# A change to a kernel

A Trainium2 kernel in raw Bass for eight cores. Each change is traced through the code before it is run; then its result is given, and at the end why.

## The inputs

From the reference program:

~~~python
kernel_name = 'mk_sandwich_d1_jaxref_1024_da26eb'
def setup_inputs(seed: int = 0):
    np.random.seed(seed)
    _w = jnp.asarray
    def _L0_attn_setup():
        import jax, jax.numpy as jnp
        import numpy as np
        import math
        EMB = 1024
        HEADS = 16
        W_STD = 0.02
        key = jax.random.key(seed)
        kx, kk, kq, kv, ku = jax.random.split(key, 5)
        b, t, e = (2, 2048, EMB)
        x = jax.random.normal(kx, (b, t, e), dtype=jnp.float32)
        Wk = jax.random.normal(kk, (e, e), dtype=jnp.float32) * W_STD
        Wq = jax.random.normal(kq, (e, e), dtype=jnp.float32) * W_STD
        lim = 1.0 / math.sqrt(e)
        Wv = jax.random.uniform(kv, (e, e), dtype=jnp.float32, minval=-lim, maxval=lim)
        Wu = jax.random.uniform(ku, (e, e), dtype=jnp.float32, minval=-lim, maxval=lim)
        bu = jnp.zeros((e,), dtype=jnp.float32)
        return {'x': x, 'Wk': Wk, 'Wq': Wq, 'Wv': Wv, 'Wu': Wu, 'bu': bu}
    _L0_attn_in = _L0_attn_setup()
    def _L0_ffn_setup():
        import jax, jax.numpy as jnp
        import numpy as np
        R = 64
        key = jax.random.key(seed)
        k1, k2, k3 = jax.random.split(key, 3)
        B, S, D_IN, D_OUT = (8, 4096, 1024, 1024)
        x = jax.random.normal(k1, (B, S, D_IN), dtype=jnp.float32)
        weight = jax.random.normal(k2, (D_OUT, D_IN), dtype=jnp.float32) * (1.0 / np.sqrt(D_IN))
        disha = jax.random.normal(k3, (R, D_OUT), dtype=jnp.float32) * 0.01
        return {'x': x, 'weight': weight, 'disha': disha}
    _L0_ffn_in = _L0_ffn_setup()
    _d = {
        "L0_attn_x": _L0_attn_in["x"],
        "L0_attn_Wk": _L0_attn_in["Wk"],
        "L0_attn_Wq": _L0_attn_in["Wq"],
        "L0_attn_Wv": _L0_attn_in["Wv"],
        "L0_attn_Wu": _L0_attn_in["Wu"],
        "L0_attn_bu": _L0_attn_in["bu"],
        "L0_ffn_weight": _L0_ffn_in["weight"],
        "L0_ffn_disha": _L0_ffn_in["disha"],
    }
    _x0 = _d["L0_attn_x"]
    _d["L0_attn_x"] = jax.random.normal(jax.random.fold_in(jax.random.key(seed), 1), (16, 2048, 1024), dtype=_x0.dtype)
    del _x0
    return _d
~~~

## The kernel

This version passes the check below. Parts that the changes do not touch are left out, as marked.

~~~python
import contextlib
import numpy as np
import ml_dtypes
import concourse.bass as bass
import concourse.mybir as mybir
from concourse.bass_utils import run_bass_kernel_spmd
F32 = mybir.dt.float32
BF16 = mybir.dt.bfloat16
AF = mybir.ActivationFunctionType
ALU = mybir.AluOpType
NB = 2
T = 2048
D = 1024
NTC = 16
NDC = 8
NFC = 8
NW = 4
NUN = NB * NW * NFC
NST = 16
NG = NUN * NST
NGL = NG - NFC * NST
NIT = NB * NTC
QR = 10
EPS = 1e-5
SCALE = 0.125
class Chain:
    def __init__(self, eng, sem):
        self.eng, self.sem, self.n = eng, sem, 0
    def tick(self, inst):
        inst.then_inc(self.sem, 1)
        self.n += 1
    def wait(self):
        self.eng.wait_ge(self.sem, self.n)
class Timetable:
    def __init__(self):
        self.order = []
        self.at = {}
        self.fill = [[] for _ in range(NG)]
        self.head = [[] for _ in range(4)]
# ... lines 40 to 43 left out
        for n in range(NG // 8 - 1):
            if n % 2 or 8 * n >= NGL:
                self.due.append((8 * n + 10, [("A", n)]))
        for tc in range(NTC):
            self.due.append((self.ln_step(tc) + 12, [("L", tc, 0), ("L", tc, 1)]))
        self.due.sort()
        for c in range(4):
            self.head[c] = [("K", 0, 0, c)]
            if c < 2:
                self.head[c] += [("Q", 0, c, 0)]
            self.head[c] += [("V", 0, 0, 2 * c), ("V", 0, 0, 2 * c + 1)]
            for g in self.head[c]:
                self.enter(g)
        for b in range(NB):
            for w in range(NW):
                self.window(b, w)
        n0 = NIT - 2
        self.tail = [("A", NG // 8 - 1), ("Y", n0, 0), ("Y", n0, 1), ("Y", n0 + 1, 0),
                     ("Y", n0 + 1, 1)]
        for g in self.tail:
            self.enter(g)
        self.services()
    def enter(self, g):
        self.at[g] = len(self.order)
        self.order.append(g)
    @staticmethod
    def step(s):
        if s < NGL:
            u, st = divmod(s, NST)
            return u, st // 8, st % 8
        sub, k = divmod(s - NGL, NST * NFC // 2)
        return NUN - NFC + k // 8, sub, k % 8
    @staticmethod
    def parts(g):
        if g[0] == "gap":
            return g[1]
        if g[0] == "K":
            return NDC - g[2]
        if g[0] == "Q":
            return g[3] + 1
        if g[0] == "A":
            return 2 if 8 * g[1] >= NGL else 4
        if g[0] in ("X", "L"):
            return 4
        return 16 if g[0] == "V" else 8
    @staticmethod
    def weight(g):
        return {"V": 0.5, "X": 0.28, "L": 0.28, "A": 0.28}.get(g[0], 1.0)
    def lay(self, groups, s0, s1):
        def attempt(rate):
            t, ends, due, out = float(s0), list(self.ends), list(self.due), []
            todo = list(groups)
            while todo or (due and due[0][0] < s1):
                if due and due[0][0] <= t:
                    now = due.pop(0)[1]
                elif todo:
                    now = [todo.pop(0)]
                else:
                    t = max(t, due[0][0])
                    continue
                for g in now:
                    if g[0] == "gap":
                        t += g[1]
                        continue
                    t = max(t, ends[-2] + 2)
                    n = self.parts(g)
                    took = max(n * self.weight(g) / rate, 1.0)
                    run = {}
                    for i in range(n):
                        run.setdefault(int(t + i * took / n), []).append(i)
                    out.append((g, run))
                    t += took
                    ends = [ends[-1], max(run)]
            return t, ends, due, out
        lo, hi = 0.5, 40.0
        for _ in range(30):
            mid = (lo + hi) / 2
            if attempt(mid)[0] > s1:
                lo = mid
            else:
                hi = mid
        _, self.ends, self.due, out = attempt(hi)
        for g, run in out:
            self.enter(g)
            for s, i in run.items():
                self.fill[s].append((g, i[0], i[-1] + 1))
            self.done[g] = max(run)
    @staticmethod
    def ln_step(tc):
        return NFC * NST * (1 + tc // 7) + 4 + 18 * (tc % 7)
    def window(self, b, w):
        wi = b * NW + w
        s0 = wi * NFC * NST
        y = [[("Y", (wi - 1) * 4 + t, h) for h in range(2)] for t in range(4)]
        x = [[("X", (wi - 1) * 4 + t, h) for h in range(2)] for t in range(4)]
        f = [[("F", (wi - 1) * 4 + t, h) for h in range(2)] for t in range(4)]
        if w == 0:
            late = [y[0], y[1] + x[0], f[0], y[2] + x[1], f[1], y[3] + x[2], f[2] + x[3],
                    [("gap", 2)] + f[3]]
            for fc in range(NFC):
                g = [("Q", b, 1, 0)] if b and fc == 0 else []
                if fc < 7:
                    g += [("K", b, fc + 1, q) for q in range(4)]
                    g += [("Q", b, 0, fc + 1), ("Q", b, 1, fc + 1)]
                p = fc // 2 + 1
                if p < 4:
                    g += [("V", b, p, 4 * (fc % 2) + i) for i in range(4)]
                if wi:
                    g += late[fc]
                lead = 5 if wi == 0 and fc == 0 else 0
                self.lay(g, s0 + fc * NST + lead, s0 + (fc + 1) * NST - 1)
        elif w < 3:
            q = [("Q", b, w + 1, fc) for fc in range(NFC)]
            self.due += [(s0 + 16 * fc - 15, [q[fc]]) for fc in range(2, NFC)]
            self.due.sort()
            self.lay([q[0], q[1]], s0, s0 + 14)
            gap = ("gap", 2)
            self.lay([*y[0], *y[1], gap, *x[0], gap, *f[0], *y[2], *x[1], gap, *f[1], *y[3], *x[2],
                      gap, *f[2], *x[3], gap, *f[3]], s0 + 15, s0 + 127)
        elif b + 1 < NB:
            gap = ("gap", 2)
            self.lay([], s0, s0 + 14)
            self.lay([*y[0], *y[1], *x[0], gap, *f[0], *y[2], *x[1], gap, *f[1], *y[3], *x[2], gap,
                      *f[2]], s0 + 15, s0 + 94)
            self.lay([*x[3]] + [("K", b + 1, 0, i) for i in range(4)] + [*f[3], ("Q", b + 1, 0, 0)]
                     + [("V", b + 1, 0, i) for i in range(8)], s0 + 94, s0 + 126)
        else:
            gap = ("gap", 2)
            n = NIT - 4
            self.lay([], s0, s0 + 14)
            yl, xl, fl = [[[(k, n + i, h) for h in range(2)] for i in range(2)] for k in "YXF"]
            self.lay([*y[0], *y[1], gap, *x[0], gap, *f[0], *y[2], *x[1], gap, *f[1], *y[3]],
                     s0 + 15, s0 + 73)
            self.lay([*x[2], gap, *f[2], *yl[0], *x[3], gap, *f[3], *yl[1], *xl[0], gap,
                      *fl[0], ("gap", 4), *xl[1], gap, *fl[1]], s0 + 74, s0 + 126)
    def services(self):
        self.dve = [[] for _ in range(NG + len(self.tail) + 1)]
# ... lines 181 to 187 left out
        def put(s, it):
            self.sp[s].append(it)
        def drain(s, upto=None, most=1):
            while chain and (most > 0 or upto in chain):
# ... lines 192 to 194 left out
                if it[0] in ("Lb", "Yb", "Ye", "Fb"):
                    self.pool[s].append(("rs", it[0], it[1]))
                if it[0] == "Fd":
                    put(min(s + 1, max(s, NG)), ("out", it[1]))
                    if it[1] + 2 < NIT:
                        put(min(s + 5, max(s, NG)), ("xo", it[1] + 2))
                elif it[0] == "Lc":
                    if it[1] + 1 < NTC:
                        put(s + 1, ("xl", it[1] + 1))
        def after(g, s):
            if g[0] == "V":
                self.dve[s].append(("ev", g))
                if g[3] == 7 and (g[2] + 2 < 4 or g[1] + 1 < NB):
                    nb, np_ = (g[1], g[2] + 2) if g[2] + 2 < 4 else (g[1] + 1, g[2] - 2)
                    self.pool[s].append(("wv", nb, np_))
            elif g[0] == "K":
                self.dve[s].append(("ev", g))
                if g[3] == 3:
                    nb, nf = (g[1], g[2] + 2) if g[2] + 2 < 8 else (g[1] + 1, g[2] - 6)
                    if nb < NB:
                        self.pool[s].append(("wk", nb, nf))
                        mask.append((s + 6, ("mk", nb, nf)))
            elif g[0] == "Q":
                self.dve[s].append(("ev", g))
                if g[2]:
                    i = self.wq_order.index((g[1], 0 if g[2] == 1 else g[2], g[3])) + 2
                    if i < len(self.wq_order):
                        self.pool[s].append(("wq", i))
                        mask.append((s + 6, ("mq", i)))
            elif g[0] == "Y":
                drain(s, ("Yc", g[1] - 1), 0)
                self.dve[s].append(("ev", g))
                chain.extend([("Ya", g[1])] if g[2] == 0 else
                             [(i, g[1]) for i in ("Yb", "Yc", "Yd", "Ye", "Yf")])
                if g[2] == 1:
                    if (g[1] + 2) // 4 == g[1] // 4 and g[1] + 2 < NIT - 2:
                        put(s + 1 if s < NG else s, ("ao", g[1] + 2))
            elif g[0] == "A":
                self.dve[s].append(("ev", g))
                u, sub, _ = self.step(8 * g[1])
                if not (8 * g[1] >= NGL and sub):
                    put(s + 1 if s < NG else s, ("ob", g[1]))
                if u % NFC == NFC - 1 and not (8 * g[1] >= NGL and sub):
                    n = u // NFC * 4 + (2 * sub if 8 * g[1] >= NGL else 0)
                    put(s + 3 if s < NG else s, ("ao", n))
                    put(s + 3 if s < NG else s, ("ao", n + 1))
            elif g[0] == "X":
                self.dve[s].append(("ev", g))
            elif g[0] == "L":
                self.dve[s].append(("ev", g))
                if g[2] == 1:
                    put(s + 1, ("ls", g[1]))
            else:
                drain(s, ("Fd", g[1] - 1), 0)
                self.dve[s].append(("ev", g))
                chain.extend([("Fa", g[1])] if g[2] == 0 else
                             [("Fb", g[1]), ("Fc", g[1]), ("Fd", g[1])])
        mask = [(0, ("mk", 0, 1)), (0, ("mq", 1)), (7, ("mk", 0, 2)), (7, ("mq", 2))]
        room = 0.0
        self.pool[0] = [("wk", 0, 2), ("wq", 2), ("wv", 0, 2)]
        for s in range(NG):
            u, st = divmod(s, NST)
            wi, fc = divmod(u, NFC)
            k = s - wi * NFC * NST
            if st % 8 == 7:
                self.dve[s].append(("norm", s // 8))
            if 8 <= s < 72 and s % 4 == 0:
                self.pool[s].append(("wu" if s < 40 else "wf", (s - 8) // 4 % 8))
            if wi == 0 and fc == 7 and st < 8:
                chain.append(("weff", st))
            if wi == 1 and k == 0:
                self.sp[s].append(("xo", 0))
                self.sp[s].append(("xo", 1))
# ... lines 268 to 292 left out
        self.rs_at = {}
        for items in self.pool:
            for it in items:
                if it[0] == "rs":
                    self.rs_at[(it[1], it[2])] = len(self.rs_at)
def build_nc():
    tt = Timetable()
    nc = bass.Bass("TRN2", target_bir_lowering=False)
    x_d = nc.dram_tensor("x", [NB, T, D], F32, kind="ExternalInput").ap()
    w_d = {k: nc.dram_tensor(k, [D, D], F32, kind="ExternalInput").ap()
           for k in ("wk", "wq", "wu", "wf")}
    w_d["wv"] = nc.dram_tensor("wv", [512, 2048], F32, kind="ExternalInput").ap()
    bu_d = nc.dram_tensor("bu", [1, D], F32, kind="ExternalInput").ap()
    disha_d = nc.dram_tensor("disha", [64, D], F32, kind="ExternalInput").ap()
    mku_d = nc.dram_tensor("mku", [128, 128], BF16, kind="ExternalInput").ap()
    mkl_d = nc.dram_tensor("mkl", [128, 128], BF16, kind="ExternalInput").ap()
    ln_d = nc.dram_tensor("ln_b", [T, D], BF16).ap()
    o_d = nc.dram_tensor("o_b", [2, D, 512], BF16).ap()
    out_d = nc.dram_tensor("out", [NB, T, D], F32, kind="ExternalOutput").ap()
    es = contextlib.ExitStack()
    def sb(name, shape, dt):
        return es.enter_context(nc.sbuf_tensor(name, shape, dt))
    def pst(name, n):
        return es.enter_context(nc.psum_tensor(name, [128, n], F32))
    def sem(name):
        return es.enter_context(nc.semaphore(name))
    kfm = sb("kfm", [128, NFC * T], BF16)
    vp = sb("vp", [128, NTC * 16 * 65], BF16)
    lnxt = sb("lnxt", [128, NDC * T], BF16)
    qf = sb("qf", [128, QR * 512], BF16)
    wut = sb("wut", [128, NDC * D], BF16)
    wft = sb("wft", [128, NDC * D], BF16)
    wkb = [sb(f"wkb{j}", [128, D], BF16) for j in range(2)]
    wqb = [sb(f"wqb{j}", [128, D], BF16) for j in range(2)]
    wvb = [sb(f"wvb{j}", [128, NDC * 256], BF16) for j in range(2)]
    pt = [sb(f"pt{j}", [128, 1024], BF16) for j in range(4)]
    ob = [sb(f"ob{j}", [128, 512], BF16) for j in range(2)]
    aot = [sb(f"aot{j}", [128, D], BF16) for j in range(2)]
    xt = [sb(f"xt{j}", [128, D], F32) for j in range(3)]
    yt = sb("yt", [128, D], F32)
    xt.append(yt)
    obt = [sb(f"obt{j}", [128, 512], BF16) for j in range(2)]
    lnt = sb("lnt", [128, D], BF16)
    ft = sb("ft", [128, D], F32)
    lnb = [sb(f"lnb{j}", [128, D], BF16) for j in range(3)]
    lnx2 = sb("lnx2", [128, D], BF16)
    bub = sb("bub", [128, D], F32)
    mku = sb("mku_s", [128, 128], BF16)
    mkl = sb("mkl_s", [128, 128], BF16)
# ... lines 342 to 344 left out
    def fam(pfx):
        t = sb(pfx, [128, 2 * 18], F32)
        return [dict(st=t[:, 18 * j:18 * j + 12], mv=t[:, 18 * j + 12:18 * j + 14],
                     mean=t[:, 18 * j + 12:18 * j + 13], var=t[:, 18 * j + 13:18 * j + 14],
                     rstd=t[:, 18 * j + 14:18 * j + 15], nb=t[:, 18 * j + 15:18 * j + 16],
                     ve=t[:, 18 * j + 16:18 * j + 17], nm=t[:, 18 * j + 17:18 * j + 18])
                for j in range(2)]
    fam1, famy, famx, famf = fam("fa"), fam("fy"), fam("fx"), fam("ff")
    psS = [pst("psS0", 1024), pst("psS1", 1024)]
    psO = [pst("psO0", 512), pst("psO1", 512)]
    psF = [pst("psF0", 512), pst("psF1", 512)]
    lnp = [lnb[0], lnb[1], lnb[2], lnx2]
    d2 = aot[0]
    ld_mask, ld_bu, ld_disha = sem("ld_mask"), sem("ld_bu"), sem("ld_disha")
    ld_wk = [sem(f"ld_wk{j}") for j in range(2)]
    ld_wq = [sem(f"ld_wq{j}") for j in range(2)]
    ld_wv = [sem(f"ld_wv{j}") for j in range(2)]
    ld_wu, ld_wf = sem("ld_wu"), sem("ld_wf")
    m_wk, m_wq, d2_rdy, weff = sem("m_wk"), sem("m_wq"), sem("d2_rdy"), sem("weff")
    ld_x = [sem(f"ld_x{j}") for j in range(4)]
    ln1_st, ln1a, ln1b = sem("ln1_st"), sem("ln1a"), sem("ln1b")
    idn_v, tr_mm, tr_ev = sem("idn_v"), sem("tr_mm"), sem("tr_ev")
    st_ln = sem("st_ln")
    ln_ld1 = sem("ln_ld1")
    ones_v = sem("ones_v")
    s_mm, p_exp, av_mm, nrm = sem("s_mm"), sem("p_exp"), sem("av_mm"), sem("nrm")
    f_mm, f_ev = sem("f_mm"), sem("f_ev")
    st_ob = [sem(f"st_ob{j}") for j in range(2)]
    ld_ao = [sem(f"ld_ao{j}") for j in range(2)]
    t_x, t_xe, t_f = sem("t_x"), sem("t_xe"), sem("t_f")
    ln2_b, o_rdy = sem("ln2_b"), sem("o_rdy")
# ... lines 376 to 380 left out
    def sync_program(e):
        def lnx_dst(tc):
            return lnxt[:].rearrange("p (dc t) -> p dc t", dc=NDC)[:, :, tc * 128:(tc + 1) * 128]
# ... lines 384 to 395 left out
        for s in range(NG + len(tt.tail) + 1):
            for it in tt.sp[s]:
                if it[0] == "ao":
# ... lines 399 to 402 left out
                    if n >= 2:
                        e.wait_ge(f_mm, tt.at[("Y", n - 2, 1)] + 1)
                    done = 64 * (wi + 1) if wi < NB * NW - 1 else 64 * (wi + 1 + t // 2)
                    e.wait_ge(st_ob[0], done)
# ... lines 407 to 410 left out
                elif it[0] == "ob":
# ... lines 412 to 415 left out
                    q0, nq = (2 * sub, 2) if 8 * n >= NGL else (0, 4)
                    e.wait_ge(f_ev, tt.at[("A", n)] + 1)
                    if fc == 0 and wi >= 2:
                        e.wait_ge(f_mm, tt.at[("Y", (wi - 2) * 4 + 3, 1)] + 1)
                    e.dma_start(o_d[wi % 2, fc * 128:(fc + 1) * 128, q0 * 128:(q0 + nq) * 128],
                                obt[k % 2][:, 0:nq * 128]).then_inc(st_ob[k % 2], 16)
# ... lines 422 to 426 left out
                elif it[0] == "ls":
                    tc = it[1]
                    e.wait_ge(f_ev, tt.at[("L", tc, 1)] + 1)
                    e.dma_start(ln_d[tc * 128:(tc + 1) * 128, :], lnt[:]).then_inc(st_ln, 16)
                elif it[0] == "xo":
                    n = it[1]
                    if n < 2:
                        e.wait_ge(ln1a, NTC)
                    else:
                        e.wait_ge(st_out[n % 2], 16 * (n // 2))
                    e.dma_start(xt[n % 2][:], x_d[n // NTC, (n % NTC) * 128:(n % NTC + 1) * 128, :]
                                ).then_inc(ld_x[n % 2], 16)
                elif it[0] == "xl":
                    tc = it[1]
                    if tc == 0:
                        e.wait_ge(ln1a, NTC)
                    else:
                        e.wait_ge(ln1b, tc)
                    e.dma_start(xt[2][:], x_d[1, tc * 128:(tc + 1) * 128, :]).then_inc(ld_x[2], 16)
                else:
                    tc = it[1]
                    e.wait_ge(st_ln, 16 * (tc + 1))
                    if tc == 0:
                        e.wait_ge(f_mm, tt.at[("Q", 0, 3, 7)] + 1)
                    e.dma_start(lnx_dst(tc), ln_d[tc * 128:(tc + 1) * 128, :]
                                .rearrange("p (dc t) -> p dc t", dc=NDC)).then_inc(ln_ld1, 16)
        for j in range(2):
            e.wait_ge(st_out[j], 16 * NIT // 2)
    def pe_program(e):
        def s_step(s):
# ... lines 457 to 459 left out
            if u == 0 and sub == 0:
                e.wait_ge(f_ev, max(tt.at[("Q", 0, 0, 0)], tt.at[("K", 0, 0, (2 * j + 1) // 4)]) + 1)
            elif sub == 0 and j == 0:
                e.wait_ge(f_ev, max(tt.at[("Q", b, w, fc)], tt.at[("K", b, fc, 3)]) + 1)
            if s >= 2:
                e.wait_ge(p_exp, s - 1)
# ... lines 466 to 475 left out
        def av_step(s):
            u, sub, j = tt.step(s)
            b, w, fc = u // 32, (u // 8) % 4, u % 8
            n = s // 8
            ps, p = psO[n % 2], pt[s % 4]
            if s == 0:
                e.wait_ge(ones_v, 1)
            if j == 0 and n >= 2:
                e.wait_ge(nrm, n - 1)
            if u == 0 and sub == 0:
                e.wait_ge(f_ev, tt.at[("V", 0, 0, j)] + 1)
            elif sub == 0 and j == 0 and w == 0 and fc % 2 == 0:
                e.wait_ge(f_ev, tt.at[("V", b, fc // 2, 7)] + 1)
            e.wait_ge(p_exp, s + 1)
            for i in range(2):
                kc = 2 * j + i
                for h in range(2):
                    for qb in range(2):
                        v0 = (kc * 16 + fc * 2 + h) * 65
                        c0 = (h * 2 + qb) * 66
                        m = e.matmul(ps[:, c0:c0 + 65],
                                     p[:, h * 512 + i * 256 + qb * 128:
                                       h * 512 + i * 256 + (qb + 1) * 128],
                                     vp[:, v0:v0 + 65],
                                     start=(kc == 0 and h == 0 and qb == 0), stop=(kc == NTC - 1),
                                     skip_group_check=True)
            m.then_inc(av_mm, 1)
        def ln_wait(b, c):
            if b == 0:
                e.wait_ge(tr_ev, 8 * (c + 1))
            else:
                e.wait_ge(ln_ld1, 64 * (c + 1))
        def group(g, lo, hi):
            gi = tt.at[g]
            ps = psF[gi % 2]
            if lo == 0 and gi >= 2:
                e.wait_ge(f_ev, gi - 1)
            if g[0] == "K":
                _, b, fc, q = g
                if lo == 0:
                    e.wait_ge(m_wk, b * NFC + fc + 1)
                    if fc == 0:
                        ln_wait(b, q)
                for i in range(lo, hi):
                    dc = fc + i
# ... lines 521 to 523 left out
            elif g[0] == "Q":
                _, b, w, fc = g
                qi = tt.wq_order.index((b, 0 if w == 1 else w, fc))
                if lo == 0:
                    e.wait_ge(m_wq, qi + 1)
                    if fc == 0 and w < 2:
                        ln_wait(b, w)
                for i in range(lo, hi):
                    m = e.matmul(ps[:, :], wqb[qi % 2][:, i * 128:(i + 1) * 128],
                                 lnxt[:, i * T + w * 512:i * T + (w + 1) * 512],
                                 start=(i == 0), stop=(i == fc))
            elif g[0] == "V":
                _, b, p, tp = g
                if lo == 0:
                    e.wait_ge(ld_wv[p % 2], 16 * (b * 2 + p // 2 + 1))
                    if p == 0:
                        ln_wait(b, tp // 2)
                for i in range(lo, hi):
                    k, dc = divmod(i, NDC)
                    t0 = dc * T + (2 * tp + k) * 128
                    m = e.matmul(ps[:, k * 256:(k + 1) * 256], lnxt[:, t0:t0 + 128],
                                 wvb[p % 2][:, dc * 256:(dc + 1) * 256],
                                 start=(i == 0), stop=(dc == NDC - 1), skip_group_check=True)
            elif g[0] == "A":
                n = g[1]
                u, sub, _ = tt.step(8 * n)
                q0 = 2 * sub if 8 * n >= NGL else 0
                e.wait_ge(nrm, n + 1)
                for i in range(lo, hi):
                    m = e.matmul(ps[:, i * 128:(i + 1) * 128],
                                 ob[u % 2][:, (q0 + i) * 128:(q0 + i + 1) * 128], idn[:],
                                 start=(i == 0), stop=True, skip_group_check=True)
            elif g[0] in ("X", "L"):
                _, n, half = g
                src = lnb[2] if g[0] == "X" else lnb[n % 2]
                if lo == 0:
                    e.wait_ge(ln2_b if g[0] == "X" else ln1b, n + 1)
                for i in range(lo, hi):
                    dc = 4 * half + i
                    m = e.matmul(ps[:, i * 128:(i + 1) * 128], src[:, dc * 128:(dc + 1) * 128],
                                 idn[:], start=(i == 0), stop=True, skip_group_check=True)
            elif g[0] == "Y":
                _, n, half = g
                src, q0 = aot[n % 2], 0
                if n >= NIT - 2:
                    src, q0 = wvb[0], (n % 2) * D
                    if lo == 0:
                        e.wait_ge(f_ev, tt.at[("A", NG // 8 - 1)] + 1)
                elif lo == 0:
                    e.wait_ge(ld_ao[n % 2], 16 * (n // 2 + 1))
                    e.wait_ge(ld_wu, 128)
                for i in range(lo, hi):
                    m = e.matmul(ps[:, :], src[:, q0 + i * 128:q0 + (i + 1) * 128],
                                 wut[:, i * D + half * 512:i * D + (half + 1) * 512],
                                 start=(i == 0), stop=(i == NDC - 1))
            else:
                _, n, half = g
                if lo == 0:
                    e.wait_ge(f_ev, tt.at[("X", n, 1)] + 1)
                    e.wait_ge(weff, 8)
                for i in range(lo, hi):
# ... lines 585 to 587 left out
            if hi == tt.parts(g):
                m.then_inc(f_mm, 1)
        def turn(tc):
            for h in range(2):
# ... lines 592 to 606 left out
        for i, g in enumerate(first):
# ... lines 608 to 610 left out
            if i in (4, 8):
                s_step(i // 2 - 2)
                s_step(i // 2 - 1)
        e.wait_ge(tr_ev, 2 * NTC)
        def paired(s):
            return s // (NFC * NST) % NW == 0
# ... lines 617 to 651 left out
    def act_program(e):
        def normalise(tc):
            e.wait_ge(ln1_st, tc + 1)
            if tc >= 4:
                e.wait_ge(tr_mm, 2 * (tc - 3))
            f = fam1[tc % 2]
            e.activation(lnp[tc % 4][:], xt[tc % 4][:], AF.Identity, bias=f["nb"],
                         scale=f["rstd"]).then_inc(ln1a, 1)
        def turned(tc):
            for h in range(2):
                e.wait_ge(tr_mm, 2 * tc + h + 1)
                dst = lnxt[:].rearrange("p (dc t) -> p dc t", dc=NDC)
                e.activation(dst[:, 4 * h:4 * h + 4, tc * 128:(tc + 1) * 128],
                             psO[h][:, :].rearrange("p (dc t) -> p dc t", dc=4), AF.Copy
                             ).then_inc(tr_ev, 1)
        def exp(s):
            e.wait_ge(s_mm, s + 1)
            if s >= 4:
                e.wait_ge(av_mm, s - 3)
            e.activation(pt[s % 4][:, :], psS[s % 2][:, :], AF.Exp, scale=SCALE
                         ).then_inc(p_exp, 1)
# ... lines 673 to 687 left out
    def dve_program(e):
        own = Chain(e, dve_own)
        def stats(f, src):
            e.bn_stats(f["st"][:, 0:6], src[:, 0:512])
            own.tick(e.bn_stats(f["st"][:, 6:12], src[:, 512:1024]))
        def moments(f):
            own.wait()
            own.tick(e.bn_aggr(f["mv"], f["st"]))
            own.wait()
            e.tensor_scalar(f["ve"], f["var"], EPS, None, ALU.add).then_inc(v_rdy, 1)
        def evict(g):
            gi = tt.at[g]
            ps = psF[gi % 2]
            e.wait_ge(f_mm, gi + 1)
            if g[0] == "K":
                _, b, fc, q = g
                if b:
                    e.wait_ge(s_mm, ((b * NW - 1) * NFC + fc + 1) * NST)
                op = e.tensor_copy(kfm[:, fc * T + q * 512:fc * T + (q + 1) * 512], ps[:, :])
            elif g[0] == "Q":
                _, b, w, fc = g
                u = (b * NW + w) * NFC + fc
                if u >= QR:
                    e.wait_ge(s_mm, (u - QR + 1) * NST)
                op = e.tensor_copy(qf[:, (u % QR) * 512:(u % QR + 1) * 512], ps[:, :])
            elif g[0] == "V":
                _, b, p, tp = g
                if b:
                    e.wait_ge(av_mm, ((b * NW - 1) * NFC + 2 * p + 2) * NST)
                op = e.tensor_copy(
                    vp[:].rearrange("p (tc g c) -> p tc g c", tc=NTC, g=16)
                    [:, 2 * tp:2 * tp + 2, 4 * p:4 * p + 4, 0:64],
                    ps[:, :].rearrange("p (tc g c) -> p tc g c", tc=2, g=4))
            elif g[0] == "A":
                k = a_order.index(g[1])
                w = 128 * tt.parts(g)
                u, sub, _ = tt.step(8 * g[1])
                if 8 * g[1] >= NGL and sub:
                    fc = u % NFC
                    op = e.tensor_copy(wvb[0][:].rearrange("p (t c) -> p t c", t=2)
                                       [:, :, fc * 128:(fc + 1) * 128],
                                       ps[:, 0:w].rearrange("p (t c) -> p t c", t=2))
                else:
                    if k >= 2:
                        e.wait_ge(st_ob[k % 2], 16 * (k // 2))
                    op = e.tensor_copy(obt[k % 2][:, 0:w], ps[:, 0:w])
            elif g[0] == "X":
                _, n, h = g
                if n and h == 0:
                    e.wait_ge(f_mm, tt.at[("F", n - 1, 1)] + 1)
                elif n == 0 and h == 0:
                    e.wait_ge(tr_mm, 2 * NTC)
                op = e.tensor_copy(lnx2[:, h * 512:(h + 1) * 512], ps[:, :])
            elif g[0] == "L":
# ... lines 742 to 745 left out
            elif g[0] == "Y":
# ... lines 747 to 749 left out
                elif h == 0:
                    e.wait_ge(ln1a, NTC)
                op = e.tensor_tensor(yt[:, h * 512:(h + 1) * 512], ps[:, :],
                                     bub[:, h * 512:(h + 1) * 512], ALU.add)
            else:
# ... lines 755 to 757 left out
                op = e.tensor_copy(ft[:, h * 512:(h + 1) * 512], ps[:, :])
            op.then_inc(f_ev, 1)
        def norm(n):
            u, sub, _ = tt.step(8 * n)
            ps, j = psO[n % 2], n % 2
            o4 = ps[:, 0:264].rearrange("p (h qb c) -> p h qb c", h=2, qb=2)
            e.wait_ge(av_mm, (n + 1) * 8)
            own.tick(e.reciprocal(rct[j][:].rearrange("p (h qb) -> p h qb", h=2),
                                  o4[:, :, :, 64]))
            own.wait()
            if 8 * n >= NGL:
                if n - 2 >= NGL // 8:
                    e.wait_ge(f_mm, tt.at[("A", n - 2)] + 1)
                else:
                    e.wait_ge(f_mm, tt.at[("A", 2 * (u - 2) + 1)] + 1)
            elif u >= 2 and sub == 0:
                e.wait_ge(f_mm, tt.at[("A", 2 * (u - 2) + 1)] + 1)
            e.tensor_tensor(ob[u % 2][:, sub * 256:(sub + 1) * 256].rearrange(
                                "p (qb h s) -> p h qb s", qb=2, h=2),
# ... lines 777 to 779 left out
        def mask_wk(b, fc):
            n = b * NFC + fc
            e.wait_ge(ld_wk[n % 2], 16 * (n // 2 + 1))
            e.tensor_mul(wkb[n % 2][:, 0:128], wkb[n % 2][:, 0:128], mkl[:]).then_inc(m_wk, 1)
        def mask_wq(i):
            fc = tt.wq_order[i][2]
            e.wait_ge(ld_wq[i % 2], 16 * (i // 2 + 1))
            c = wqb[i % 2][:, fc * 128:(fc + 1) * 128]
            e.tensor_mul(c, c, mku[:]).then_inc(m_wq, 1)
        def ln1_head(tc):
            f = fam1[tc % 2]
            e.wait_ge(ld_x[tc % 4], 16 * (tc // 4 + 1))
            if tc >= 2:
                e.wait_ge(ln1a, tc - 1)
            stats(f, xt[tc % 4])
            moments(f)
            e.tensor_scalar(f["nm"], f["mean"], -1.0, None, ALU.mult).then_inc(v_rdy, 1)
# ... lines 797 to 815 left out
        for s in range(NG + len(tt.tail) + 1):
            for it in tt.dve[s]:
# ... lines 818 to 832 left out
                elif it[0] == "La":
                    tc = it[1]
                    e.wait_ge(ld_x[2], 64 + 16 * (tc + 1))
                    if tc == 0:
                        e.wait_ge(ln1a, NTC)
                    e.bn_stats(fam1[tc % 2]["st"][:, 0:6], xt[2][:, 0:512])
                elif it[0] == "Lb":
# ... lines 840 to 842 left out
                elif it[0] == "Lc":
# ... lines 844 to 846 left out
                    if tc < 2:
                        e.wait_ge(tr_mm, 2 * NTC)
                    else:
                        e.wait_ge(f_mm, tt.at[("L", tc - 2, 1)] + 1)
                    e.tensor_scalar(lnb[tc % 2][:], xt[2][:], f["mean"], f["rstd"],
                                    ALU.subtract, ALU.mult).then_inc(ln1b, 1)
                elif it[0] == "Ya":
                    n = it[1]
                    e.wait_ge(f_ev, tt.at[("Y", n, 0)] + 1)
                    e.bn_stats(famy[n % 2]["st"][:, 0:6], yt[:, 0:512])
                elif it[0] == "Yb":
                    n = it[1]
                    f = famy[n % 2]
                    e.wait_ge(f_ev, tt.at[("Y", n, 1)] + 1)
                    own.tick(e.bn_stats(f["st"][:, 6:12], yt[:, 512:1024]))
                    moments(f)
# ... lines 863 to 866 left out
                    e.tensor_scalar(f["nb"], f["mean"], f["rstd"], -1.0, ALU.mult, ALU.mult)
# ... lines 868 to 879 left out
                elif it[0] == "Yf":
# ... lines 881 to 885 left out
                    elif n:
                        e.wait_ge(f_mm, tt.at[("X", n - 1, 1)] + 1)
                    else:
                        e.wait_ge(tr_mm, 2 * NTC)
                    e.tensor_scalar(lnb[2][:], xt[n % 2][:], f["mean"], f["rstd"],
                                    ALU.subtract, ALU.mult).then_inc(ln2_b, 1)
# ... lines 892 to 901 left out
                    own.tick(e.tensor_scalar(f["nb"], f["mean"], f["rstd"],
                                             famy[n % 2]["nb"], ALU.mult, ALU.subtract))
                    own.wait()
                    own.tick(e.tensor_scalar(x[:], x[:], f["nb"], None, ALU.subtract))
# ... lines 906 to 908 left out
                elif it[0] == "Fa":
                    n = it[1]
                    e.wait_ge(f_ev, tt.at[("F", n, 0)] + 1)
                    e.bn_stats(famf[n % 2]["st"][:, 0:6], ft[:, 0:512])
                elif it[0] == "Fb":
                    n = it[1]
                    f = famf[n % 2]
                    e.wait_ge(f_ev, tt.at[("F", n, 1)] + 1)
                    own.tick(e.bn_stats(f["st"][:, 6:12], ft[:, 512:1024]))
                    moments(f)
# ... lines 919 to 922 left out
                    own.tick(e.tensor_scalar(f["nb"], f["mean"], f["rstd"],
                                             famy[n % 2]["nb"], ALU.mult, ALU.subtract))
                    own.wait()
                    own.tick(e.tensor_scalar(x[:], x[:], f["nb"], None, ALU.subtract))
# ... lines 927 to 932 left out
    def pool_program(e):
        def load_wk(b, fc):
            n = b * NFC + fc
            if n >= 2:
                pb, pf = divmod(n - 2, NFC)
                e.wait_ge(f_mm, tt.at[("K", pb, pf, 3)] + 1)
            e.dma_start(wkb[n % 2][:, 0:(NDC - fc) * 128],
                        w_d["wk"][fc * 128:(fc + 1) * 128, fc * 128:D]).then_inc(ld_wk[n % 2], 16)
        def load_wq(i):
            fc = tt.wq_order[i][2]
            if i >= 2:
                pb, pw, pf = tt.wq_order[i - 2]
                e.wait_ge(f_mm, tt.at[("Q", pb, 1 if pw == 0 else pw, pf)] + 1)
            e.dma_start(wqb[i % 2][:, 0:(fc + 1) * 128],
                        w_d["wq"][fc * 128:(fc + 1) * 128, 0:(fc + 1) * 128]
                        ).then_inc(ld_wq[i % 2], 16)
        def load_wv(b, p):
            n = b * 4 + p
            if n >= 2:
                e.wait_ge(f_mm, tt.at[("V", (n - 2) // 4, (n - 2) % 4, 7)] + 1)
            e.dma_start(wvb[n % 2][:], w_d["wv"][p * 128:(p + 1) * 128, :]
                        ).then_inc(ld_wv[n % 2], 16)
        own = Chain(e, pool_own)
        own.tick(e.memset(mhalf[:], -0.5))
        own.wait()
        for tc in range(NTC):
            f = fam1[tc % 2]
            e.wait_ge(v_rdy, 2 * tc + 2)
            if tc >= 2:
                e.wait_ge(ln1a, tc - 1)
            own.tick(e.tensor_tensor(f["rstd"], f["ve"], mhalf[:], ALU.pow))
            own.wait()
            e.tensor_tensor(f["nb"], f["nm"], f["rstd"], ALU.mult).then_inc(ln1_st, 1)
            if tc in (1, 9):
                load_wk(0, tc // 8)
                load_wq(tc // 8)
            if tc in (3, 11):
                load_wv(0, tc // 8)
        for s in range(NG + len(tt.tail) + 1):
            for it in tt.pool[s]:
                if it[0] == "wk":
                    load_wk(it[1], it[2])
                elif it[0] == "wq":
                    load_wq(it[1])
                elif it[0] == "wv":
                    load_wv(it[1], it[2])
                elif it[0] in ("wu", "wf"):
                    k, i = it
# ... lines 981 to 984 left out
                else:
                    k = tt.rs_at[(it[1], it[2])]
                    f = {"Lb": fam1, "Yb": famy, "Ye": famx, "Fb": famf, "Ta": famf}[it[1]][it[2] % 2]
                    e.wait_ge(v_rdy, 2 * NTC + k + 1)
                    e.tensor_tensor(f["rstd"], f["ve"], mhalf[:], ALU.pow).then_inc(r_rdy, 1)
    with es, nc.Block() as block:
# ... lines 991 to 994 left out
        block.sync(sync_program)
    return nc
_NC_CACHE = None
def kernel(L0_attn_x, L0_attn_Wk, L0_attn_Wq, L0_attn_Wv, L0_attn_Wu,
           L0_attn_bu, L0_ffn_weight, L0_ffn_disha):
    global _NC_CACHE
    x = np.ascontiguousarray(np.asarray(L0_attn_x, dtype=np.float32))
    wk = np.asarray(L0_attn_Wk, dtype=np.float32).reshape(8, 128, 8, 128)
    wk = np.ascontiguousarray(wk.transpose(0, 3, 2, 1)).reshape(D, D)
    wq = np.asarray(L0_attn_Wq, dtype=np.float32).reshape(8, 128, 8, 128)
    wq = np.ascontiguousarray(wq.transpose(0, 3, 2, 1)).reshape(D, D)
    wv = np.asarray(L0_attn_Wv, dtype=np.float32).reshape(4, 256, 8, 128)
    wv = np.ascontiguousarray(wv.transpose(0, 3, 2, 1)).reshape(512, 2048)
    wu = np.ascontiguousarray(np.asarray(L0_attn_Wu, dtype=np.float32).T)
    bu = np.ascontiguousarray(np.asarray(L0_attn_bu, dtype=np.float32)).reshape(1, D)
    wf = np.ascontiguousarray(np.asarray(L0_ffn_weight, dtype=np.float32).T)
    dh = np.ascontiguousarray(np.asarray(L0_ffn_disha, dtype=np.float32))
    mku = np.triu(np.ones((128, 128), dtype=np.float32)).astype(ml_dtypes.bfloat16)
    mkl = np.tril(np.ones((128, 128), dtype=np.float32)).astype(ml_dtypes.bfloat16)
    if _NC_CACHE is None:
        _NC_CACHE = build_nc()
    nc = _NC_CACHE
# ... lines 1017 to 1026 left out
~~~

## The check

Each version is built for the chip and then run in the instruction-level simulator with its race detector on. The run must end, and the outputs must be finite and agree with the reference within bounds. A version can fail by a data race, a semaphore race, a deadlock, NaN or inf, wrong values, a read of memory that it has not written, or a refusal by the build. The simulator fills memory that was never written with NaN and refuses most reads of bytes that still belong to an earlier tile.

## Change 1, to the kernel above

~~~diff
--- before.py
+++ after.py
@@ -21,6 +21,7 @@
 NGL = NG - NFC * NST
 NIT = NB * NTC
 QR = 10
+NVH = 14
 EPS = 1e-5
 SCALE = 0.125
 class Chain:
@@ -51,7 +52,7 @@
             self.head[c] = [("K", 0, 0, c)]
             if c < 2:
                 self.head[c] += [("Q", 0, c, 0)]
-            self.head[c] += [("V", 0, 0, 2 * c), ("V", 0, 0, 2 * c + 1)]
+            self.head[c] += [("V", 0, 0, 4 * c + i) for i in range(4) if 4 * c + i < NVH]
             for g in self.head[c]:
                 self.enter(g)
         for b in range(NB):
@@ -85,10 +86,10 @@
             return 2 if 8 * g[1] >= NGL else 4
         if g[0] in ("X", "L"):
             return 4
-        return 16 if g[0] == "V" else 8
+        return 8
     @staticmethod
     def weight(g):
-        return {"V": 0.5, "X": 0.28, "L": 0.28, "A": 0.28}.get(g[0], 1.0)
+        return {"X": 0.28, "L": 0.28, "A": 0.28}.get(g[0], 1.0)
     def lay(self, groups, s0, s1):
         def attempt(rate):
             t, ends, due, out = float(s0), list(self.ends), list(self.due), []
@@ -142,15 +143,16 @@
                     [("gap", 2)] + f[3]]
             for fc in range(NFC):
                 g = [("Q", b, 1, 0)] if b and fc == 0 else []
+                if wi == 0 and fc == 0:
+                    g += [("V", 0, 0, tc) for tc in range(NVH, NTC)]
                 if fc < 7:
                     g += [("K", b, fc + 1, q) for q in range(4)]
                     g += [("Q", b, 0, fc + 1), ("Q", b, 1, fc + 1)]
-                p = fc // 2 + 1
-                if p < 4:
-                    g += [("V", b, p, 4 * (fc % 2) + i) for i in range(4)]
+                if 1 <= fc < 4:
+                    g += [("V", b, 1, tc) for tc in range(NTC) if tc % 3 == fc - 1]
                 if wi:
                     g += late[fc]
-                lead = 5 if wi == 0 and fc == 0 else 0
+                lead = 2 if wi == 0 and fc == 0 else 0
                 self.lay(g, s0 + fc * NST + lead, s0 + (fc + 1) * NST - 1)
         elif w < 3:
             q = [("Q", b, w + 1, fc) for fc in range(NFC)]
@@ -163,10 +165,11 @@
         elif b + 1 < NB:
             gap = ("gap", 2)
             self.lay([], s0, s0 + 14)
-            self.lay([*y[0], *y[1], *x[0], gap, *f[0], *y[2], *x[1], gap, *f[1], *y[3], *x[2], gap,
-                      *f[2]], s0 + 15, s0 + 94)
-            self.lay([*x[3]] + [("K", b + 1, 0, i) for i in range(4)] + [*f[3], ("Q", b + 1, 0, 0)]
-                     + [("V", b + 1, 0, i) for i in range(8)], s0 + 94, s0 + 126)
+            self.lay([*y[0], *y[1], gap, *x[0], gap, *f[0], *y[2], *x[1]], s0 + 14, s0 + 62)
+            v = [("V", b + 1, 0, tc) for tc in range(NTC)]
+            k = [("K", b + 1, 0, q) for q in range(4)]
+            self.lay([*v[0:3], *f[1], *v[3:5], *y[3], *v[5:7], *x[2], *k[0:2], *f[2], *x[3], *v[7:12],
+                      *k[2:4], *f[3], *v[12:16], ("Q", b + 1, 0, 0)], s0 + 65, s0 + 126)
         else:
             gap = ("gap", 2)
             n = NIT - 4
@@ -204,9 +207,8 @@
         def after(g, s):
             if g[0] == "V":
                 self.dve[s].append(("ev", g))
-                if g[3] == 7 and (g[2] + 2 < 4 or g[1] + 1 < NB):
-                    nb, np_ = (g[1], g[2] + 2) if g[2] + 2 < 4 else (g[1] + 1, g[2] - 2)
-                    self.pool[s].append(("wv", nb, np_))
+                if g[3] == NTC - 1 and (g[2] == 0 or g[1] + 1 < NB):
+                    self.pool[s].append(("wv", g[1] + g[2], 1 - g[2]))
             elif g[0] == "K":
                 self.dve[s].append(("ev", g))
                 if g[3] == 3:
@@ -251,7 +253,7 @@
                              [("Fb", g[1]), ("Fc", g[1]), ("Fd", g[1])])
         mask = [(0, ("mk", 0, 1)), (0, ("mq", 1)), (7, ("mk", 0, 2)), (7, ("mq", 2))]
         room = 0.0
-        self.pool[0] = [("wk", 0, 2), ("wq", 2), ("wv", 0, 2)]
+        self.pool[0] = [("wk", 0, 2), ("wq", 2)]
         for s in range(NG):
             u, st = divmod(s, NST)
             wi, fc = divmod(u, NFC)
@@ -301,7 +303,7 @@
     x_d = nc.dram_tensor("x", [NB, T, D], F32, kind="ExternalInput").ap()
     w_d = {k: nc.dram_tensor(k, [D, D], F32, kind="ExternalInput").ap()
            for k in ("wk", "wq", "wu", "wf")}
-    w_d["wv"] = nc.dram_tensor("wv", [512, 2048], F32, kind="ExternalInput").ap()
+    w_d["wv"] = nc.dram_tensor("wv", [256, 4096], F32, kind="ExternalInput").ap()
     bu_d = nc.dram_tensor("bu", [1, D], F32, kind="ExternalInput").ap()
     disha_d = nc.dram_tensor("disha", [64, D], F32, kind="ExternalInput").ap()
     mku_d = nc.dram_tensor("mku", [128, 128], BF16, kind="ExternalInput").ap()
@@ -324,7 +326,7 @@
     wft = sb("wft", [128, NDC * D], BF16)
     wkb = [sb(f"wkb{j}", [128, D], BF16) for j in range(2)]
     wqb = [sb(f"wqb{j}", [128, D], BF16) for j in range(2)]
-    wvb = [sb(f"wvb{j}", [128, NDC * 256], BF16) for j in range(2)]
+    wvb = sb("wvb", [128, NDC * 512], BF16)
     pt = [sb(f"pt{j}", [128, 1024], BF16) for j in range(4)]
     ob = [sb(f"ob{j}", [128, 512], BF16) for j in range(2)]
     aot = [sb(f"aot{j}", [128, D], BF16) for j in range(2)]
@@ -358,7 +360,7 @@
     ld_mask, ld_bu, ld_disha = sem("ld_mask"), sem("ld_bu"), sem("ld_disha")
     ld_wk = [sem(f"ld_wk{j}") for j in range(2)]
     ld_wq = [sem(f"ld_wq{j}") for j in range(2)]
-    ld_wv = [sem(f"ld_wv{j}") for j in range(2)]
+    ld_wv = sem("ld_wv")
     ld_wu, ld_wf = sem("ld_wu"), sem("ld_wf")
     m_wk, m_wq, d2_rdy, weff = sem("m_wk"), sem("m_wq"), sem("d2_rdy"), sem("weff")
     ld_x = [sem(f"ld_x{j}") for j in range(4)]
@@ -483,9 +485,9 @@
             if j == 0 and n >= 2:
                 e.wait_ge(nrm, n - 1)
             if u == 0 and sub == 0:
-                e.wait_ge(f_ev, tt.at[("V", 0, 0, j)] + 1)
-            elif sub == 0 and j == 0 and w == 0 and fc % 2 == 0:
-                e.wait_ge(f_ev, tt.at[("V", b, fc // 2, 7)] + 1)
+                e.wait_ge(f_ev, tt.at[("V", 0, 0, 2 * j + 1)] + 1)
+            elif sub == 0 and j == 0 and w == 0 and fc % 4 == 0:
+                e.wait_ge(f_ev, tt.at[("V", b, fc // 4, NTC - 1)] + 1)
             e.wait_ge(p_exp, s + 1)
             for i in range(2):
                 kc = 2 * j + i
@@ -533,17 +535,14 @@
                                  lnxt[:, i * T + w * 512:i * T + (w + 1) * 512],
                                  start=(i == 0), stop=(i == fc))
             elif g[0] == "V":
-                _, b, p, tp = g
+                _, b, p, tc = g
                 if lo == 0:
-                    e.wait_ge(ld_wv[p % 2], 16 * (b * 2 + p // 2 + 1))
+                    e.wait_ge(ld_wv, 32 * (b * 2 + p + 1))
                     if p == 0:
-                        ln_wait(b, tp // 2)
+                        ln_wait(b, tc // 4)
                 for i in range(lo, hi):
-                    k, dc = divmod(i, NDC)
-                    t0 = dc * T + (2 * tp + k) * 128
-                    m = e.matmul(ps[:, k * 256:(k + 1) * 256], lnxt[:, t0:t0 + 128],
-                                 wvb[p % 2][:, dc * 256:(dc + 1) * 256],
-                                 start=(i == 0), stop=(dc == NDC - 1), skip_group_check=True)
+                    m = e.matmul(ps[:, :], lnxt[:, i * T + tc * 128:i * T + (tc + 1) * 128],
+                                 wvb[:, i * 512:(i + 1) * 512], start=(i == 0), stop=(i == NDC - 1))
             elif g[0] == "A":
                 n = g[1]
                 u, sub, _ = tt.step(8 * n)
@@ -566,7 +565,7 @@
                 _, n, half = g
                 src, q0 = aot[n % 2], 0
                 if n >= NIT - 2:
-                    src, q0 = wvb[0], (n % 2) * D
+                    src, q0 = wvb, (n % 2) * D
                     if lo == 0:
                         e.wait_ge(f_ev, tt.at[("A", NG // 8 - 1)] + 1)
                 elif lo == 0:
@@ -711,20 +710,20 @@
                     e.wait_ge(s_mm, (u - QR + 1) * NST)
                 op = e.tensor_copy(qf[:, (u % QR) * 512:(u % QR + 1) * 512], ps[:, :])
             elif g[0] == "V":
-                _, b, p, tp = g
+                _, b, p, tc = g
                 if b:
-                    e.wait_ge(av_mm, ((b * NW - 1) * NFC + 2 * p + 2) * NST)
+                    e.wait_ge(av_mm, ((b * NW - 1) * NFC + 4 * p + 4) * NST)
                 op = e.tensor_copy(
                     vp[:].rearrange("p (tc g c) -> p tc g c", tc=NTC, g=16)
-                    [:, 2 * tp:2 * tp + 2, 4 * p:4 * p + 4, 0:64],
-                    ps[:, :].rearrange("p (tc g c) -> p tc g c", tc=2, g=4))
+                    [:, tc, 8 * p:8 * p + 8, 0:64],
+                    ps[:, :].rearrange("p (g c) -> p g c", g=8))
             elif g[0] == "A":
                 k = a_order.index(g[1])
                 w = 128 * tt.parts(g)
                 u, sub, _ = tt.step(8 * g[1])
                 if 8 * g[1] >= NGL and sub:
                     fc = u % NFC
-                    op = e.tensor_copy(wvb[0][:].rearrange("p (t c) -> p t c", t=2)
+                    op = e.tensor_copy(wvb[:, 0:2 * D].rearrange("p (t c) -> p t c", t=2)
                                        [:, :, fc * 128:(fc + 1) * 128],
                                        ps[:, 0:w].rearrange("p (t c) -> p t c", t=2))
                 else:
@@ -947,11 +946,13 @@
                         w_d["wq"][fc * 128:(fc + 1) * 128, 0:(fc + 1) * 128]
                         ).then_inc(ld_wq[i % 2], 16)
         def load_wv(b, p):
-            n = b * 4 + p
-            if n >= 2:
-                e.wait_ge(f_mm, tt.at[("V", (n - 2) // 4, (n - 2) % 4, 7)] + 1)
-            e.dma_start(wvb[n % 2][:], w_d["wv"][p * 128:(p + 1) * 128, :]
-                        ).then_inc(ld_wv[n % 2], 16)
+            n = b * 2 + p
+            if n:
+                e.wait_ge(f_mm, tt.at[("V", (n - 1) // 2, (n - 1) % 2, NTC - 1)] + 1)
+            for k in range(2):
+                e.dma_start(wvb[:, k * 2048:(k + 1) * 2048],
+                            w_d["wv"][p * 128:(p + 1) * 128, k * 2048:(k + 1) * 2048]
+                            ).then_inc(ld_wv, 16)
         own = Chain(e, pool_own)
         own.tick(e.memset(mhalf[:], -0.5))
         own.wait()
@@ -966,8 +967,8 @@
             if tc in (1, 9):
                 load_wk(0, tc // 8)
                 load_wq(tc // 8)
-            if tc in (3, 11):
-                load_wv(0, tc // 8)
+            if tc == 3:
+                load_wv(0, 0)
         for s in range(NG + len(tt.tail) + 1):
             for it in tt.pool[s]:
                 if it[0] == "wk":
@@ -1003,8 +1004,8 @@
     wk = np.ascontiguousarray(wk.transpose(0, 3, 2, 1)).reshape(D, D)
     wq = np.asarray(L0_attn_Wq, dtype=np.float32).reshape(8, 128, 8, 128)
     wq = np.ascontiguousarray(wq.transpose(0, 3, 2, 1)).reshape(D, D)
-    wv = np.asarray(L0_attn_Wv, dtype=np.float32).reshape(4, 256, 8, 128)
-    wv = np.ascontiguousarray(wv.transpose(0, 3, 2, 1)).reshape(512, 2048)
+    wv = np.asarray(L0_attn_Wv, dtype=np.float32).reshape(2, 512, 8, 128)
+    wv = np.ascontiguousarray(wv.transpose(0, 3, 2, 1)).reshape(256, 4096)
     wu = np.ascontiguousarray(np.asarray(L0_attn_Wu, dtype=np.float32).T)
     bu = np.ascontiguousarray(np.asarray(L0_attn_bu, dtype=np.float32)).reshape(1, D)
     wf = np.ascontiguousarray(np.asarray(L0_ffn_weight, dtype=np.float32).T)
~~~

### Trace

1. The hunks, in order.
 - `NVH = 14` is new. `head[c]` now holds V groups 4c..4c+3 below 14.
 - `parts` and `weight`: V becomes 8 parts at weight 1.0.
 - `window`, w == 0: V(0,0,14..15) join fc 0, and V(b,1,tc) go by `tc % 3 == fc - 1`. The lead is 2.
 - `window`, w == 3 with b = 0: V(1,0,0..15) are interleaved with Y, X, F and K.
 - `after`: the "wv" trigger is V with g[3] == 15. `pool[0]` loses ("wv", 0, 2).
 - `wv` in DRAM is [256, 4096]. `wvb` is one [128, 4096] BF16 buffer with one semaphore `ld_wv`.
 - `av_step` waits on V(0,0,2j+1) and on V(b, fc//4, 15).
 - `group` and `evict` for V use 512 columns and one token tile. The late A and Y groups address the single `wvb`.
 - `load_wv` issues two DMAs of 2048 columns. The preamble loads only (0,0). The host reshapes to (2, 512, 8, 128).

2. Space and shapes. Two buffers of 8*256 columns become one of 8*512, so SBUF does not grow. A V output is 512 fp32 columns, exactly one 2 KiB PSUM bank, within the Trainium skill's PSUM page limit of one bank per matmul. `start=(i == 0), stop=(i == NDC - 1)` runs i = 0..7, matching 8 parts. The eviction destination `[:, tc, 8 * p:8 * p + 8, 0:64]` is [128, 8, 64], and the source `(g c)` with g = 8 is the same shape. Heads 8p..8p+7 serve fc 4p..4p+3, since `v0` uses fc*2+h. The layout agrees.

3. Host layout. wv.reshape(2,512,8,128) transposed (0,3,2,1) gives (p, 128, dc, 512), flattened to [256, 4096]. Row block p and columns dc*512 are what `wvb[:, i * 512:(i + 1) * 512]` reads. The FP32-to-BF16 cast during DMA is issued from GpSimd, where the DMA page allows it.

4. Counts on `ld_wv`. Load n adds two times 16. The wait `32 * (b * 2 + p + 1)` is 32, 64, 96, 128 for n = 0..3. Could one load's increments meet an earlier load's wait? Load n waits for a V matmul of load n-1, which itself stands behind that load's full count on PE. The thresholds cannot be met early by a later pair.

5. Head. For c = 0..3 the V groups are 0-3, 4-7, 8-11, 12-13, and `ln_wait(b, tc // 4)` asks for chunk c. The calls `s_step(i // 2 - 2)` at i = 4, 8 stay while the list grows: i = 4 was K(0,0,1) and is now V(0,0,2); i = 8 was K(0,0,2) and is now V(0,0,4), if `first` follows the head lists. s_step(2) needs K(0,0,1), which sits at i = 6, so its producer is already issued. How ACT interleaves `turned` with `exp`, and where `turn` runs, is in left-out lines; no deadlock can be concluded from what is printed.

6. First p = 0 consumers. av_step(0) waits for V(0,0,1), and av_step(7) for V(0,0,15). Groups 14 and 15 are first in a lay from step 2; fc 0 holds 16 + 28 + 4 = 48 parts over 13 steps, so they end near step 6 if the initial `ends` do not delay them. The exact lag of `av_step` is left out. The order tc = 0..15 makes V(0,0,15) the last of p = 0, so that wait covers all of p = 0.

7. Reload after p = 0. `self.pool[s].append(("wv", g[1] + g[2], 1 - g[2]))` for V(0,0,15) gives ("wv", 0, 1). `load_wv(0,1)` has n = 1 and waits for `f_mm` at V(0,0,15). Every p = 0 reader precedes it on PE, and matmuls complete in program order, so the overwrite is ordered here.

8. Order of p = 1. The filter `tc % 3 == fc - 1` by hand:
 - fc 1: tc = 0, 3, 6, 9, 12, 15.
 - fc 2: tc = 1, 4, 7, 10, 13.
 - fc 3: tc = 2, 5, 8, 11, 14.

 So V(0,1,15) is the sixth of sixteen, entered in steps 16..31. The last is V(0,1,14), in steps 48..63. Every place that takes NTC - 1 as "the last" needs a look.

9. Does the av wait still cover p = 1? At fc 4, `e.wait_ge(f_ev, tt.at[("V", b, fc // 4, NTC - 1)] + 1)` covers only the first six evictions. The others lean on psF reuse: group gi starts after `e.wait_ge(f_ev, gi - 1)`, so eviction of V(0,1,14) is known once two further groups have started. V14 is consumed at sub-step j = 7, s = 71, and fc 4 lays K(0,5,0..3) from step 64, so two starts by then are likely. V11 (j = 5) and V8 (j = 4) need one and zero later starts. The cover is indirect and depends on the timetable; nothing certain fails here.

10. Does the reload after p = 1 still come behind all its readers? For V(0,1,15), `g[3] == NTC - 1` holds and `g[1] + 1 < NB` holds (1 < 2), so ("wv", 1, 0) goes to the pool list at that step, in fc 1. `load_wv(1, 0)` has n = 2 and waits `tt.at[("V", (n - 1) // 2, (n - 1) % 2, NTC - 1)] + 1`, which is V(0,1,15). That is met with V(0,1,1), 4, 7, 10, 13, 2, 5, 8, 11, 14 not yet run.

11. What then orders the overwrite? The two DMAs write `wvb[:, 0:2048]` and `wvb[:, 2048:4096]`, the whole buffer. The ten remaining groups each read all eight slices of `wvb`. Their only load wait is `e.wait_ge(ld_wv, 64)`, already met at V(0,1,0). No later `f_mm` wait stands in `load_wv`, and Pool has no other hold tied to V(0,1,14). A single buffer leaves no second slot. The DMA write and the PE reads are therefore unordered, and the data would be the p = 0 weights besides.

12. Second half-batch. V(1,1,15) triggers no load, because g[1] + 1 < NB fails, so b = 1 has no such overwrite. `load_wv(1,1)` waits for V(1,0,15), last of p = 0 in the w = 3 lay. The A eviction into `wvb[:, 0:2 * D]` comes after all V groups in `f_mm` order. The b = 1 eviction waits are av_mm 448 for p = 0, with the lay starting at 449, and 512 for p = 1, which starts after 528; they match the freed heads.

13. Weighing. The reload of `wvb` racing ten V groups follows from printed lines on every schedule. The indirect av cover and the unseen head interleaving are only possible faults. Wrong values would follow from the same overwrite, but the race detector meets the unordered write and read first. The forecast is a data race on `wvb`.

Verdict before the run: it fails with a data race (chance of passing: 4 in 100).

### Result

The version failed with a data race.

~~~text
RaceCondition: Single-core race (core 0)
READ(wvb) without proper synchronization with prior op WRITE(wvb) that updates ld_wv to 80, but this READ only waited on ld_wv >= 64. The prior op is SDMA packets on SWDGE queue 0 (qPoolDynamic) engines 0,1,2,3,4,5,6,7,8,9,10,11,12,13,14,15 (#20 on engine 0).
Prior Instruction I-25408 :  PL DMACopy out=[dt.bfloat16@wvb_set:[[4096, 128], [1, 2048]]] in=[dt.float32@wv_set:[[4096, 128], [1, 2048]]] queue=qPoolDynamic mode=Copy oob_is_err=True cce_op=AluOpType.bypass single_packet=False ant_dge_precooked=False  update:S[ld_wv]+=16
Current Instruction I-1238 :  PE Matmult out=[dt.float32@psF0_set:[[512, 128], [1, 512]]] in=[dt.bfloat16@wvb_set:[[4096, 128], [1, 512]], dt.bfloat16@lnxt_set+128:[[16384, 128], [1, 128]]] start_tensor_calc=True stop_tensor_calc=False tile_size=(128, 128) tile_position=(0, 0) 
~~~

## Trying a fix

Steps 10 and 11 found it. The 80 is 64 + 16: the first DMA of `load_wv(1, 0)`. I-1238 is a later p = 1 V matmul holding only 64. A repair must make V(b,1,15) the last p = 1 group; the fc 4 wait in `av_step` needs that too.

~~~diff
--- before.py
+++ after.py
@@ -150,5 +150,5 @@
                     g += [("Q", b, 0, fc + 1), ("Q", b, 1, fc + 1)]
                 if 1 <= fc < 4:
-                    g += [("V", b, 1, tc) for tc in range(NTC) if tc % 3 == fc - 1]
+                    g += [("V", b, 1, tc) for tc in range(NTC) if max(tc - 1, 0) // 5 == fc - 1]
                 if wi:
                     g += late[fc]
~~~

The groups become 0-5, 6-10 and 11-15, so V(b,1,15) comes last: the `f_mm` wait of `load_wv(1, 0)` covers every reader, and the fc 4 wait covers all sixteen evictions. The counts 6, 5, 5 per fc are unchanged, so `lay` gets the same load. The risk left is a later fault that the race hid, likeliest in the new w = 3 lay, whose chain order rests partly on left-out lines. Chance of passing: 85 in 100.

The patched version passed the check.

The run confirms that no race on `wvb` or later fault shows in the simulator; the patched version was not run on a chip. The patch cures the fault and gives up only the three-way interleaving of p = 1 tiles. "A repair must make V(b,1,15) the last p = 1 group" is too strong: keying the queueing in `after` and the p = 1 waits in `load_wv` and `av_step` to V(b,1,14) would also serve.

## Why change 1 failed

A wait on one group's `f_mm` count covers the groups up to it in PE order and none behind it, because matmuls complete in program order. Before the change the reload waited for V tile pair 7, which the head and window lists placed last of its p. The reordered p = 1 tiles broke that: tile 15, which the trigger and the wait both name, became the sixth of sixteen.

A chip would be harmed: the DMA can replace p = 1 weights with p = 0 weights before ten groups have read them, and since, by the DMA page, the DMA engines wait on no semaphore themselves, only a wait on the issuing Pool queue could hold the write back.

The trace in hindsight. The trace's forecast was right. Steps 8, 10 and 11 decided it: the order of p = 1 run by hand, the wait at V(0,1,15), and 64 already met.

Step 9's indirect cover for `av_step` was never tested by a run; the patched version makes tile 15 last, so the wait at fc 4 covers all sixteen evictions directly. Steps 5 and 6 rested partly on left-out lines; the patched version's pass shows that the head and its waits hold in the simulator.

To carry over. When a buffer reload or a consumer's wait is keyed to one named group as the last reader, list the new issue order after any change to how the groups are distributed, and confirm that group is still last, or key the trigger and the wait to the group that now is.
